# Two cross-attention layers, each followed by top-k routed experts

A Trainium2 kernel in Tile, and a series of changes to it. Each change is traced through the code, then its result is given.

The first loop over `s` pipelines layer 0: scores, softmax weights, division, projection, FFN and routing of 16 batches, woven from generators by `weave`, with the tensor engine's instructions kept in traced order. Rows are scattered by GpSimd DMAs into per-expert regions in DRAM, and `in_blocks` runs the experts over blocks of 256 rows. A second loop runs layer 1's attention and routing, where the tensor and vector engines keep traced order and `in_turn` adds order edges between GpSimd instructions. Tiles come from tagged pools with fixed slot counts, and data dependencies are tracked per tile, except where `declare_no_dep` releases pairs of scatters or accumulating DMAs.

## The inputs

The reference program's inputs, by name, type and shape:

~~~text
x: float32 [16, 100, 256]
ctx_1024: float32 [16, 361, 256]
g_xattn: float32 [2]
g_ffn: float32 [2]
L0_xattn_wq: float32 [256, 256]
L0_xattn_bq: float32 [256]
L0_xattn_wk: float32 [256, 256]
L0_xattn_bk: float32 [256]
L0_xattn_wv: float32 [256, 256]
L0_xattn_bv: float32 [256]
L0_xattn_wo: float32 [256, 256]
L0_xattn_bo: float32 [256]
L0_xattn_w1: float32 [256, 1024]
L0_xattn_b1: float32 [1024]
L0_xattn_w2: float32 [1024, 256]
L0_xattn_b2: float32 [256]
L0_xattn_g1: float32 [256]
L0_xattn_be1: float32 [256]
L0_xattn_g2: float32 [256]
L0_xattn_be2: float32 [256]
L0_ffn_gate_w: float32 [256, 8]
L0_ffn_gate_b: float32 [8]
L0_ffn_w1: float32 [8, 256, 512]
L0_ffn_b1: float32 [8, 512]
L0_ffn_w2: float32 [8, 256, 512]
L0_ffn_b2: float32 [8, 512]
L0_ffn_wg: float32 [8, 512, 512]
L0_ffn_bg: float32 [8, 512]
L0_ffn_w3: float32 [8, 512, 256]
L0_ffn_b3: float32 [8, 256]
L1_xattn_Wq_w: float32 [256, 256]
L1_xattn_Wq_b: float32 [256]
L1_xattn_Wk_w: float32 [256, 256]
L1_xattn_Wk_b: float32 [256]
L1_xattn_Wv_w: float32 [256, 256]
L1_xattn_Wv_b: float32 [256]
L1_xattn_Wo_w: float32 [256, 256]
L1_xattn_Wo_b: float32 [256]
L1_ffn_norm_scale: float32 [256]
L1_ffn_wg: float32 [256, 16]
L1_ffn_bg: float32 [16]
L1_ffn_w1: float32 [16, 256, 512]
L1_ffn_b1: float32 [16, 512]
L1_ffn_w2: float32 [16, 256, 256]
L1_ffn_b2: float32 [16, 256]
~~~

## The kernel

This version passes the check below. Parts that the changes do not touch are left out, as marked.

~~~python
from contextlib import ExitStack
import concourse.bass as bass
import concourse.tile as tile
from concourse import mybir
from concourse._compat import with_exitstack
F32 = mybir.dt.float32
I32 = mybir.dt.int32
SP = mybir.EngineType.SP
PE, DVE = mybir.EngineType.PE, mybir.EngineType.DVE
AF = mybir.ActivationFunctionType
ALU = mybir.AluOpType
AX = mybir.AxisListType
PSUM = bass.MemoryType.PSUM
P = 128
B, T, S, D = 16, 100, 361, 256
H, HD = 16, 16
GB = 2
GT = GB * T
PRE = [range(b, b + GB) for b in range(0, B, GB)]
POST = PRE[:-1] + [range(b, b + 1) for b in PRE[-1]]
QT = 4 * T
DFF0, DFF = 1024, 512
E0, K0 = 8, 2
E1, K1, I1 = 16, 4, 256
EPS = 1e-5
LIMIT, ALPHA = 7.0, 1.702
NTOK = B * T
BLK = 256
REGION = -(-NTOK // BLK) * BLK
def more_of(ne, k):
    return (NTOK * k - ne) // BLK
def likely_of(ne, k):
    return -(-(2 * NTOK * k - ne * BLK) // (2 * BLK))
NM0, NM1 = more_of(E0, K0), more_of(E1, K1)
NL0, NL1 = likely_of(E0, K0), likely_of(E1, K1)
KCH = [(0, 128), (128, 128), (256, S - 256)]
ROWS = ["bv0", "bo0", "b2", "g1", "be1", "g2", "be2", "bv1", "bo1", "ns"]
COLS = {}
# ... lines 39 to 43 left out
NCOLS = _at
NSMALL = 4 + E0 + E1
# ... lines 46 to 76 left out
):
    nc = tc.nc
    cp = ctx.enter_context(tc.tile_pool(name="const", bufs=1))
    wp = ctx.enter_context(tc.tile_pool(name="weights", bufs=2))
    xtp = ctx.enter_context(tc.tile_pool(name="xt", bufs=3))
    actp = ctx.enter_context(tc.tile_pool(name="act", bufs=6))
    tok = ctx.enter_context(tc.tile_pool(name="tok", bufs=8))
    sm = ctx.enter_context(tc.tile_pool(name="small", bufs=3))
    ps1 = ctx.enter_context(tc.tile_pool(name="ps1", bufs=4, space=PSUM))
    def big_ps(name):
        return ps2.tile([P, 2, 512], F32, tag="big", name=name)
    def one_ps(name):
        return ps1.tile([P, 512], F32, tag="one", name=name)
    def one_big(name):
        return ps2.tile([P, 2, BLK], F32, tag="big", name=name)
    def act(name):
        return actp.tile([P, 4, QT], F32, tag="act", name=name)
    def half(name):
        return actp.tile([P, 4, GT], F32, tag="half", bufs=4, name=name)
# ... lines 96 to 98 left out
    def attention_turn(n):
        nonlocal kvp, ps2
        turn.close()
        ps2 = turn.enter_context(
            tc.tile_pool(name=f"ps2a{n}", bufs=2 - n, space=PSUM, reuse_waits="tile")
        )
        kvp = turn.enter_context(tc.tile_pool(name=f"kv{n}", bufs=2, reuse_waits="tile"))
        vpads.clear()
        maxes.clear()
        for m in range(2 + n):
            v = kvp.tile([P, 3, H, 32], F32, tag=f"v{m}", bufs=1, name=f"v{n}_{m}")
# ... lines 110 to 113 left out
            if n == 0:
                t = kvp.tile([T, 4, 32], F32, tag=f"mx{m}", bufs=1, name=f"mx{m}")
                nc.gpsimd.memset(t, 0.0)
                maxes.append(t)
    def experts_turn(n):
        nonlocal blk, ps2
        turn.close()
        ps2 = turn.enter_context(tc.tile_pool(name=f"ps2e{n}", bufs=2, space=PSUM, reuse_waits="tile"))
        blk = turn.enter_context(tc.tile_pool(name=f"block{n}", bufs=3, reuse_waits="tile"))
    xall = cp.tile([T, B, D], F32, tag="x", name="x")
# ... lines 124 to 126 left out
    con = cp.tile([P, 2 * P + E0 * E0 + E1 * E1], F32, tag="con", name="con")
# ... lines 128 to 134 left out
    col = cp.tile([P, NCOLS], F32, tag="col", name="col")
    nc.gpsimd.dma_start(col, cols)
    row = cp.tile([P, len(ROWS), D], F32, tag="row", name="row")
    nc.gpsimd.dma_start(row, rows.partition_broadcast(P))
    small = cp.tile([P, NSMALL], F32, tag="smallrow", name="smallrow")
    nc.gpsimd.dma_start(small, smalls.partition_broadcast(P))
    eps = cp.tile([P, 1], F32, tag="eps", name="eps")
    nc.vector.memset(eps, EPS)
    def rw(name, n=T):
        return row[:n, ROWS.index(name), :]
    def cl(name, k):
        s, n = COLS[name]
        assert k < n
        return col[:, s + k : s + k + 1]
    def load_attn(wq, wk, wv, wo, layer):
        q = wp.tile([P, 2, 2 * D], F32, tag="w1", name=f"wq{layer}")
        nc.sync.dma_start(q, wq.rearrange("(c p) f -> p c f", p=P))
        k = wp.tile([P, 2, 2 * D], F32, tag="w2", name=f"wk{layer}")
        nc.sync.dma_start(k, wk.rearrange("(c p) f -> p c f", p=P))
        v = wp.tile([P, 2, D], F32, tag="w3", name=f"wv{layer}")
        nc.sync.dma_start(v, wv.rearrange("(c p) f -> p c f", p=P))
        o = wp.tile([P, 4, D], F32, tag="wo", name=f"wo{layer}", bufs=1)
        if wo is not None:
            nc.sync.dma_start(o, wo.rearrange("(c p) f -> p c f", p=P))
        return q, k, v, o
# ... lines 160 to 162 left out
    g0 = cp.tile([P, 2, E0], F32, tag="gate0", name="gate0")
    nc.gpsimd.dma_start(g0, gate0.rearrange("(c p) e -> p c e", p=P))
    g1 = cp.tile([P, 2, E1], F32, tag="gate1", name="gate1")
    nc.gpsimd.dma_start(g1, gate1.rearrange("(c p) e -> p c e", p=P))
    b3 = cp.tile([E0, D], F32, tag="b3", name="b3")
    nc.gpsimd.dma_start(b3, mb3)
    b2e = cp.tile([E1, D], F32, tag="b2e", name="b2e")
    nc.gpsimd.dma_start(b2e, eb2)
    tg = cp.tile([P, 4], F32, tag="tg", name="tg")
# ... lines 172 to 174 left out
    def counted(name, shape, pattern, base=0, channel=0):
        n = cp.tile(shape, I32, tag="counted", name=f"{name}_i")
        nc.gpsimd.iota(n, pattern=pattern, base=base, channel_multiplier=channel)
        f = cp.tile(shape, F32, tag=name, name=name)
        nc.gpsimd.tensor_copy(f, n)
        return f
# ... lines 181 to 186 left out
    ones = cp.tile([T, P], F32, tag="ones", name="ones")
    nc.gpsimd.memset(ones, 1.0)
    padrow = cp.tile([P, BLK // P, D + 1 + E1], F32, tag="padrow", name="padrow")
    nc.gpsimd.memset(padrow, 0.0)
    nc.gpsimd.tensor_copy(padrow[:, :, D], padid)
    class Experts:
        def __init__(self, layer, ne, k, nm, naccs):
            self.layer, self.ne, self.k, self.nm = layer, ne, k, nm
            self.width = D + 1 + ne
            self.rows = tc.dram_tile([ne * REGION + BLK, self.width], F32, name=f"rows{layer}")
            self.accs = [tc.dram_tile([NTOK + BLK, D], F32, name=f"acc{layer}_{n}") for n in range(naccs)]
            self.firsts = counted(f"firsts{layer}", [P, ne], [[REGION, ne]])
            self.masks = cp.tile([T, B, ne], F32, tag=f"masks{layer}", name=f"masks{layer}")
            self.scatters, self.seen = [], None
        def cleared(self, e):
            h = BLK // P
            pad = padrow[:, :, : self.width]
            n = REGION // BLK if e < self.ne else 1
            at = self.rows[e * REGION : e * REGION + n * BLK, :]
            at = at.rearrange("(r h p) c -> p h r c", p=P, h=h)
            for m in range(h):
                nc.sync.dma_start(at[:, m], pad[:, m, None, :].to_broadcast([P, n, self.width]))
        def zeroed(self):
            for acc in self.accs[1:]:
                to = acc[0:NTOK, :].rearrange("(r p) d -> p r d", p=64)
                nc.sync.dma_start(to, padrow[:64, 0, None, :D].to_broadcast([64, NTOK // 64, D]))
        def based(self, b):
            nc.sync.dma_start(self.accs[0][b * T : (b + 1) * T, :], xs[b])
        def sums(self, n, bs):
            return self.accs[n][bs.start * T : bs.stop * T, :].rearrange("(b t) d -> t b d", t=T)
        def noted(self, bs, name):
            t = sm.tile([T, GB, self.ne], F32, tag=f"seen{self.layer}", name=f"seen_{name}")
            for j, b in enumerate(bs):
                if b == 0:
                    nc.vector.memset(t[:, j, :], 0.0)
                else:
                    nc.vector.tensor_tensor(t[:, j, :], self.seen, self.masks[:, b - 1, :], ALU.add)
                self.seen = t[:, j, :]
            return t
        def placed(self, bs, seen, sel, name):
# ... lines 227 to 230 left out
            slot = pp[:T, : n * ne].rearrange("p (j e) -> p j e", j=n)
            nc.tensor.matmul(pp[:T, : n * ne], earlier, mask.rearrange(flat), start=True, stop=False)
            nc.tensor.matmul(
                pp[:T, : n * ne], ones[:, :T], seen[:, :n, :].rearrange(flat), start=False, stop=True
            )
            yield 0.6
# ... lines 237 to 241 left out
            toi = sm.tile([T, GB, k], I32, tag="toi", name=f"toi_{name}")
            nc.vector.tensor_copy(toi[:, :n, :], to)
            return toi
        def sent(self, b, row, gates, to):
            nc.scalar.copy(row[:, D : D + 1], tokid[:T, b : b + 1])
            nc.scalar.copy(row[:, D + 1 :], gates)
            for n in range(self.k):
                dma = nc.gpsimd.indirect_dma_start(
                    out=self.rows[:, :],
                    out_offset=bass.IndirectOffsetOnAxis(ap=to[:, n : n + 1], axis=0),
                    in_=row[:, :],
                    in_offset=None,
                )
                for other in self.scatters:
                    tc.declare_no_dep(dma.ins, other.ins, reason="no two tokens have one row")
                self.scatters.append(dma)
                yield dma
        def planned(self):
            ne, nm, layer = self.ne, self.nm, self.layer
            pc = one_ps(f"count{layer}")
            sums = sm.tile([T, ne], F32, tag="sums", bufs=1, name=f"sums{layer}")
            nc.vector.tensor_reduce(sums, self.masks.rearrange("p b e -> p e b"), AX.X, ALU.add)
            nc.tensor.matmul(pc[:, :ne], ones, sums, start=True, stop=True)
            cnt = blk.tile([P, ne], F32, tag="cnt", bufs=1, name=f"cnt{layer}")
            nc.vector.tensor_copy(cnt, pc[:, :ne])
            def work(name, *dims):
                n = 1
                for d in dims:
                    n *= d
                t = act(name).rearrange("p a q -> p (a q)")[:, :n]
                if len(dims) == 1:
                    return t
                return t.rearrange("p (a b) -> p a b", a=dims[0])
# ... lines 275 to 282 left out
            nblk = blk.tile([P, ne], F32, tag="nblk", bufs=1, name=f"nblk{layer}")
# ... lines 284 to 291 left out
            lo = blk.tile([P, ne], F32, tag="lo", bufs=1, name=f"lo{layer}")
            nc.vector.tensor_reduce(lo, w, AX.X, ALU.add)
            hi = blk.tile([P, ne], F32, tag="hi", bufs=1, name=f"hi{layer}")
            nc.vector.tensor_tensor(hi, lo, nblk, ALU.add)
            self.of = of = blk.tile([P, nm, ne], F32, tag=f"of{layer}", bufs=1, name=f"of{layer}")
# ... lines 297 to 302 left out
            tab = blk.tile([P, 2 * nm + 1], F32, tag=f"tab{layer}", bufs=1, name=f"tab{layer}")
# ... lines 304 to 310 left out
            some = blk.tile([P, nm], F32, tag="some", bufs=1, name=f"some{layer}")
# ... lines 312 to 316 left out
            self.tab = cp.tile([1, 2 * nm + 1], I32, tag=f"tabi{layer}", name=f"tabi{layer}")
            nc.vector.tensor_copy(self.tab, tab[0:1])
        def value(self, at, most, engines):
            return nc.values_load(
                self.tab[0:1, at : at + 1], engines=engines, min_val=0, max_val=most,
                skip_runtime_bounds_check_because="computed from counts: an expert, a row, a count of blocks",
            )
        def fetched(self, i):
            if i < self.ne:
                e, first = slice(i, i + 1), slice(i * REGION, i * REGION + BLK)
            else:
                n = i - self.ne
                e = bass.ds(self.value(n, self.ne - 1, [SP]), 1)
                first = bass.ds(self.value(self.nm + n, self.ne * REGION, [SP]), BLK)
            xg = blk.tile([P, 2, self.width], F32, tag="xg", bufs=4, name=f"xg{self.layer}_{i}")
# ... lines 332 to 334 left out
            for sent in self.scatters:
                tc.add_manual_dep(
                    got.ins, sent.ins.name,
                    mybir.DependencyInfo(mybir.DependencyClass.Sync, mybir.DependencyReason.DATA),
                    reason="a block's rows may come from any of them",
                )
            return e, xg
        def opened(self, i, xg):
# ... lines 343 to 345 left out
            else:
                w = blk.tile([P, 2, ne], F32, tag="wsel", name=f"wsel_{name}")
                of = self.of[:, i - ne, None, :].to_broadcast([P, 2, ne])
                nc.vector.tensor_tensor(w, xg[:, :, D + 1 :], of, ALU.mult)
                gt = blk.tile([P, 2], F32, tag="gt", name=f"bgt_{name}")
                nc.vector.tensor_reduce(gt, w, AX.X, ALU.add)
            ids = blk.tile([P, 2], I32, tag="ids", bufs=6, name=f"ids_{name}")
# ... lines 353 to 358 left out
            xt = blk.tile([P, 2, BLK], F32, tag="bxt", name=f"bxt_{name}")
            nc.scalar.copy(xt, pt.rearrange("p (c q) -> p c q", c=2))
            return xt, gt, ids
        def biases(self, i, names, nf):
# ... lines 363 to 367 left out
            w = blk.tile([P, ns, nf, ne], F32, tag="bsel", name=f"bsel{self.layer}_{i}")
            of = self.of[:, i - ne, None, None, :].to_broadcast([P, ns, nf, ne])
            nc.vector.tensor_tensor(w, every.rearrange("p s e f -> p s f e"), of, ALU.mult)
            t = blk.tile([P, ns, nf], F32, tag="bias", name=f"bias{self.layer}_{i}")
            nc.vector.tensor_reduce(t, w, AX.X, ALU.add)
            return lambda s, f: t[:, s, f : f + 1]
        def closed(self, i, py, gt, ids):
            name = f"{self.layer}_{i}"
            y = blk.tile([P, 2, D], F32, tag="by", bufs=6, name=f"by_{name}")
# ... lines 377 to 380 left out
            for h in range(2):
# ... lines 382 to 387 left out
                )
                for other in mine:
                    tc.declare_no_dep(added.ins, other.ins, reason="an expert has a token once")
                mine.append(added)
    def normed(tiles, name):
        n = len(tiles)
        st = sm.tile([T, n, 6], F32, tag="st", name=f"st_{name}")
        mv = sm.tile([T, n, 2], F32, tag="mv", name=f"mv_{name}")
        for j, t in enumerate(tiles):
            nc.vector.bn_stats(st[:, j, :], t)
            nc.vector.bn_aggr(mv[:, j, :], st[:, j, :])
        rs = sm.tile([T, n], F32, tag="rs", name=f"rs_{name}")
        nc.scalar.activation(rs, mv[:, :, 1], AF.Sqrt, bias=eps[:T])
        nc.vector.reciprocal(rs, rs)
        def write(j, to):
            nc.vector.tensor_scalar(
                to, tiles[j], mv[:, j, 0:1], rs[:, j : j + 1], ALU.subtract, ALU.mult
            )
        return write
    def transposed(t, xt, j, name):
        pt = one_ps(f"tr_{name}")
        ptv = pt[:, 0 : 2 * T].rearrange("p (c q) -> p c q", c=2)
        for c in range(2):
            nc.tensor.transpose(ptv[:, c, :], t[:, c * P : (c + 1) * P], ident[:T, :T])
        nc.scalar.copy(xt[:, :, j * T : (j + 1) * T], ptv)
    def queries(xt, wq, bias, name):
        qt = half(f"q_{name}")
        for c in range(4):
            ps = one_ps(f"qps_{name}_{c}")
            for hc in range(2):
                nc.tensor.matmul(
                    ps[:, :GT], wq[:, hc, c * P : (c + 1) * P], xt[:, hc, :], start=(hc == 0), stop=(hc == 1)
                )
            nc.scalar.activation(qt[:, c, :], ps[:, :GT], AF.Identity, bias=cl(bias, c))
            yield 0.8
        return qt
    def all_of(steps):
        while True:
            try:
                next(steps)
            except StopIteration as end:
                return end.value
    STOP = object()
    def weave_all(main, fills, loose, ratio):
        due = 0.0
        queue, parked = [*loose, *fills], []
        for t in main:
            queue, parked = parked + queue, []
            due += 4.0 if t is None else ratio * t
            while due > 0 and queue:
                t = next(queue[0], STOP)
                if t is STOP:
                    queue.pop(0)
                elif t is None:
                    parked.append(queue.pop(0))
                else:
                    due -= t
        rest = []
        for steps in parked + queue:
            if any(steps is f for f in fills):
                for _ in steps:
                    pass
            else:
                rest.append(steps)
        return rest
    def weave(main, fill, ratio, due=0.0):
        while due > 0:
            t = next(fill, STOP)
            if t is STOP:
                break
            due -= t or 0.0
        for t in main:
            due += ratio * t
            while due > 0:
                t = next(fill, STOP)
                if t is STOP:
                    break
                due -= t or 0.0
        for _ in fill:
            pass
    def context(b, name):
        cx = kvp.tile([P, 2, S], F32, tag="ctx", name=f"ctx_{name}")
        nc.sync.dma_start(cx, ctxT[b].rearrange("(c p) s -> p c s", p=P))
        return cx
    def keys_values(b, me, wk, wv, bk, bv, name):
        cx = me.pop("cx")
        me["kt"] = kt = kvp.tile([P, 4, S], F32, tag="kt", name=f"kt_{name}")
        for c in range(4):
            ps = one_ps(f"kps_{name}_{c}")
            for hc in range(2):
                nc.tensor.matmul(
                    ps[:, :S], wk[:, hc, c * P : (c + 1) * P], cx[:, hc, :], start=(hc == 0), stop=(hc == 1)
                )
            nc.scalar.activation(kt[:, c, :], ps[:, :S], AF.Identity, bias=cl(bk, c))
            yield 1.2
        me["vp"] = vp = vpads[b % len(vpads)]
        for kc, (k0, kn) in enumerate(KCH):
            ps = one_ps(f"vps_{name}_{kc}")
            for hc in range(2):
                nc.tensor.matmul(
                    ps[:kn, :D], cx[:, hc, k0 : k0 + kn], wv[:, hc, :], start=(hc == 0), stop=(hc == 1)
                )
            nc.vector.tensor_tensor(
                vp[:kn, kc, :, 0:HD],
                ps[:kn, :D].rearrange("p (h d) -> p h d", h=H),
                rw(bv, kn).rearrange("p (h d) -> p h d", h=H),
                ALU.add,
            )
            yield 0.85
    def scores(kt, q, kc, name):
        k0, kn = KCH[kc]
        ps = [big_ps(f"sc_{name}_{kc}_{pr}") for pr in range(2)]
        for c in range(4):
            for i in range(4):
                r = 32 * i
                nc.tensor.matmul(
                    ps[i // 2][:kn, i % 2, c * T : (c + 1) * T],
                    kt[r : r + 32, c, k0 : k0 + kn],
                    q[r : r + 32, c, :],
                    start=True,
                    stop=True,
                )
        return ps
# ... lines 511 to 525 left out
    def projected(ct, wo, name):
        ps = one_ps(f"op_{name}")
        for c in range(4):
            nc.tensor.matmul(
                ps[:T, :D], ct[:, c * T : (c + 1) * T], wo[:, c, :], start=(c == 0), stop=(c == 3)
            )
        return ps[:T, :D]
    def routed(ex, g, xt, gw, bias0, gate):
        ne, k, name = ex.ne, ex.k, f"{ex.layer}_{g}"
        bs = POST[g]
        n = len(bs)
        pl, pe = one_ps(f"lg_{name}"), one_ps(f"eq_{name}")
        def part(i):
            return pl[:T, i * n * ne : (i + 1) * n * ne].rearrange("p (j e) -> p j e", j=n)
        lg, ex_lg, rank = part(0), part(1), part(2)
        for j in range(n):
            for hc in range(2):
                nc.tensor.matmul(
                    lg[:, j, :], xt[:, hc, j * T : (j + 1) * T], gw[:, hc, :], start=(hc == 0), stop=False
                )
            nc.tensor.matmul(
                lg[:, j, :], ones[0:1, :T], small[0:1, bias0 : bias0 + ne], start=False, stop=True
            )
        full = [T, n, ne, ne]
        own = sm.tile([T, GB, ne], F32, tag="own", bufs=2, name=f"own_{name}")[:, :n]
        nc.scalar.copy(own, lg)
        yield 1.7
        yield None
        other = lg[:, :, None, :].to_broadcast(full)
        own = own[:, :, :, None].to_broadcast(full)
        first = before[ne][:T].rearrange("p (e f) -> p e f", e=ne)[:, None, :, :].to_broadcast(full)
        eq = pe[:T, : n * ne * ne].rearrange("p (j e f) -> p j e f", j=n, e=ne)
        ab = sm.tile([T, GB, ne, ne], F32, tag="cmp", bufs=1, name=f"cmp_{name}")[:, :n]
        nc.vector.tensor_tensor(ab, other, own, ALU.is_gt)
        nc.vector.tensor_tensor(eq, other, own, ALU.is_equal)
        nc.vector.tensor_tensor(eq, eq, first, ALU.mult)
        nc.vector.tensor_tensor(ab, ab, eq, ALU.add)
# ... lines 563 to 566 left out
        sel = sm.tile([T, GB, k, ne], F32, tag="sel", bufs=2, name=f"sel_{name}")[:, :n]
# ... lines 568 to 573 left out
        top = sm.tile([T, GB], F32, tag="top", name=f"top_{name}")[:, :n]
# ... lines 575 to 581 left out
        gates = sm.tile([T, GB, ne], F32, tag="gates", name=f"gates_{name}")[:, :n]
# ... lines 583 to 586 left out
    def add_biases(gates, bias, ne, g, name):
        pt = one_ps(f"gt_{name}")
        bs = POST[g]
        n = len(bs)
        for j in range(n):
            nc.tensor.transpose(pt[:ne, j * T : (j + 1) * T], gates[:, j, :], ident[:T, :T])
        gt = sm.tile([E1, GT], F32, tag="gt", name=f"gt_{name}", bufs=2)
# ... lines 594 to 596 left out
        for j in range(n):
            xb = xs[bs[j]]
            ps = one_ps(f"gb_{name}_{j}")
            nc.tensor.matmul(
                ps[:T, :D], gt[:ne, j * T : (j + 1) * T], bias[:ne, :], start=True, stop=True
            )
            nc.vector.tensor_tensor(xb, ps[:T, :D], xb, ALU.add)
            yield 0.5
    ex0 = Experts(0, E0, K0, NM0, 1)
    ex1 = Experts(1, E1, K1, NM1, 2)
    def in_blocks(ex, likely, load, opens, work):
        def run(blocks):
# ... lines 609 to 632 left out
    w1 = wp.tile([P, 2, DFF0], F32, tag="wg", name="fw1")
    nc.sync.dma_start(w1, fw1.rearrange("(c p) f -> p c f", p=P))
    w2 = wp.tile([P, DFF0 // P, D], F32, tag="wg", name="fw2")
# ... lines 636 to 639 left out
    def prepare0(g):
        bs = PRE[g]
        write = normed([xs[b] for b in bs], f"a0_{g}")
        for j, b in enumerate(bs):
            xns[b] = t = tok.tile([T, D], F32, tag="xn", bufs=8, name=f"xn0_{b}")
            write(j, t)
    def start0(g):
        xt = xtp.tile([P, 2, GT], F32, tag="xt", name=f"xt0_{g}")
        for j, b in enumerate(PRE[g]):
            transposed(xns[b], xt, j, f"a0_{b}")
            nc.gpsimd.tensor_tensor(xns[b], xns[b], rw("bo0"), ALU.add)
            nc.gpsimd.tensor_tensor(xs[b], xs[b], rw("be2"), ALU.add)
            yield 0.4
        qts[g] = yield from queries(xt, wq, "bq0", f"0_{g}")
    def query(b):
        return qts[b // GB][:, :, b % GB * T : (b % GB + 1) * T]
    def maxima0(b):
        name, me = f"0_{b}", at[b]
        kt, q, mx = me["kt"], query(b), maxes[b % 2]
        for c in range(4):
            ps = [big_ps(f"mx_{name}_{c}_{pr}") for pr in range(2)]
            for i in range(4):
                r = 32 * i
                nc.tensor.matmul(
                    ps[i // 2][:T, i % 2, :S], q[r : r + 32, c, :], kt[r : r + 32, c, :], start=True, stop=True
                )
            for pr in range(2):
                nc.vector.tensor_reduce(
                    mx[:, 2 * pr : 2 * pr + 2, HD + c], ps[pr][:T, :, :S], AX.X, ALU.max
                )
            yield 1.0
    def lowered0(b):
        name, me = f"0_{b}", at[b]
        pm = one_ps(f"mt_{name}")
        nc.tensor.transpose(pm[:, :T], maxes[b % 2].rearrange("p i r -> p (i r)"), ident[:T, :T])
        me["qf"] = qf = kvp.tile([P, 4, T], F32, tag="qf", name=f"qf_{name}")
        nc.vector.tensor_tensor(qf, query(b), pm[:, None, :T].to_broadcast([P, 4, T]), ALU.subtract)
        yield 0.2
    def scores0(b):
        name, me = f"0_{b}", at[b]
        me["es"] = es = []
        for kc, (_, kn) in enumerate(KCH):
            e = act(f"e_{name}_{kc}")
            ps = scores(me["kt"], me["qf"], kc, name)
            for pr in range(2):
                nc.scalar.activation(
                    e[:kn, 2 * pr : 2 * pr + 2, :], ps[pr][:kn, :, :QT], AF.Exp, scale=HD**-0.5
                )
            yield 1.0
            es.append(e)
    def weighted0(b):
        name, me = f"0_{b}", at[b]
        po = yield from weighted(me["es"], me["vp"], name)
        me["ct"] = ct = kvp.tile([P, QT], F32, tag="ct", name=f"ct_{name}")
        nc.scalar.copy(ct, po[:, :QT])
    def divided0(b):
        name, ct = f"0_{b}", at[b]["ct"]
        pd = one_ps(f"den_{name}")
        nc.tensor.matmul(pd[:, :QT], spread, ct, start=True, stop=True)
        rd = kvp.tile([P, 4, T], F32, tag="qf", name=f"rd_{name}")
        rd = rd.rearrange("p c q -> p (c q)")
        nc.vector.reciprocal(rd, pd[:, :QT])
        nc.vector.tensor_tensor(ct, ct, rd, ALU.mult)
        yield 0.7
    def projected0(b):
        pj = projected(at[b]["ct"], wo, f"0_{b}")
        nc.vector.tensor_tensor(xns[b], pj, xns[b], ALU.add)
        at[b] = None
        yield 1.7
    ffns, routes = {}, {}
    def normalised0(g):
        bs = POST[g]
        write = normed([xns[b] for b in bs], f"b0_{g}")
        hiddens[g] = ys = []
        for j, b in enumerate(bs):
            y = tok.tile([T, D], F32, tag="y", bufs=5, name=f"y0_{b}")
            write(j, y)
            nc.gpsimd.tensor_tensor(y, y, rw("g1"), ALU.mult)
            nc.gpsimd.tensor_tensor(y, y, rw("be1"), ALU.add)
            ys.append(y)
    def hidden0(g):
        ys = hiddens.pop(g)
        yt = xtp.tile([P, 2, GT], F32, tag="xt", name=f"yt0_{g}")
        n = len(ys)
        for j in range(n):
            transposed(ys[j], yt, j, f"b0_{POST[g][j]}")
            nc.gpsimd.tensor_tensor(ys[j], ys[j], rw("b2"), ALU.add)
            yield 0.4
# ... lines 728 to 741 left out
    def ffn0(g):
        bs = POST[g]
        ys, hs = ffns.pop(g)
        for j, b in enumerate(bs):
            ps = one_ps(f"f0_{b}")
# ... lines 747 to 756 left out
            nc.vector.tensor_tensor(ys[j], ps[:T, :D], ys[j], ALU.add)
        write = normed(ys, f"c0_{g}")
        for j, b in enumerate(bs):
            write(j, ys[j])
            nc.gpsimd.tensor_tensor(ys[j], ys[j], rw("g2"), ALU.mult)
            nc.gpsimd.tensor_tensor(xs[b], xs[b], ys[j], ALU.add)
        write = normed([xs[b] for b in bs], f"m0_{g}")
        routes[g] = rows = []
        for j, b in enumerate(bs):
            t = tok.tile([T, ex0.width], F32, tag="xr", bufs=6, name=f"xr0_{b}")
            write(j, t[:, :D])
            rows.append(t)
    def route0(g):
        rows = routes[g]
        xt = xtp.tile([P, 2, GT], F32, tag="xt", name=f"xt1_{g}")
        for j, b in enumerate(POST[g]):
            transposed(rows[j], xt, j, f"m0_{b}")
            yield 0.4
        routes[g] = rows, *(yield from routed(ex0, g, xt, g0, 4, 2))
    def send0(g):
        bs = POST[g]
        rows, gates, sel, seen = routes.pop(g)
        toi = yield from ex0.placed(bs, seen, sel, f"0_{g}")
        for j, b in enumerate(bs):
            for _ in ex0.sent(b, rows[j], gates[:, j, :], toi[:, j, :]):
                pass
        yield from add_biases(gates, b3, E0, g, f"m0_{g}")
        for b in bs:
            ex0.based(b)
    def chain(*steps):
        for n in steps:
            yield from n
    def turn_of(groups, n, steps, s):
        for g, bs in enumerate(groups):
            if bs[-1] + n == s:
                return steps(g)
        return None
    with tc.manual_schedule(engines={PE}):
# ... lines 795 to 798 left out
        for s in range(B + 6):
            first, second, fill1, fill2 = [], [], [], []
            if s + 1 < B:
                at[s + 1]["cx"] = context(s + 1, f"0_{s + 1}")
            for n in (2 * s, 2 * s + 1):
                if n < E0:
                    ex0.cleared(n)
                elif n < E0 + E1:
                    ex1.cleared(n - E0)
            if s == E0 // 2:
                ex0.cleared(E0)
                ex1.cleared(E1)
                ex0.zeroed()
                ex1.zeroed()
            if 0 <= s - 1 < B:
                first.append(scores0(s - 1))
            if 0 <= s - 2 < B - 1:
                fill1.append(divided0(s - 2))
            if s < B:
                fill1.append(keys_values(s, at[s], wk, wv, "bk0", "bv0", f"0_{s}"))
            if 0 <= s - 2 < B:
                fill1.append(projected0(s - 2))
            weave(chain(*first), chain(*fill1), 3.0, 0.7)
            if s < B:
                second.append(maxima0(s))
            if 0 <= s - 1 < B:
                second.append(weighted0(s - 1))
            if s == B:
                second.append(divided0(s - 1))
            if s < B:
                second.append(lowered0(s))
            turn_of(POST, 2, normalised0, s)
            turn_of(PRE, -4, prepare0, s)
            fill2 = [
                turn_of(POST, 3, ffn0, s),
                turn_of(POST, 5, send0, s),
                turn_of(PRE, -2, start0, s),
                turn_of(POST, 4, route0, s),
                turn_of(POST, 2, hidden0, s),
            ]
            weave(chain(*second), chain(*filter(None, fill2)), 2.2)
    experts_turn(0)
    NF = DFF // P
    m0 = [{} for _ in range(E0 + NM0)]
    def load0(i):
        one, m0[i]["xg"] = ex0.fetched(i)
        w1 = wp.tile([P, 2, DFF], F32, tag="w1", name=f"mw1_{i}")
        nc.sync.dma_start(w1, mw1[one].rearrange("o (c p) f -> p (o c) f", p=P))
        w2 = wp.tile([P, 2, DFF], F32, tag="w2", name=f"mw2_{i}")
        nc.sync.dma_start(w2, mw2[one].rearrange("o (c p) f -> p (o c) f", p=P))
        wg = wp.tile([P, NF, DFF], F32, tag="wg", name=f"mwg_{i}")
        nc.sync.dma_start(wg, mwg[one].rearrange("o (c p) f -> p (o c) f", p=P))
        w3 = wp.tile([P, NF, D], F32, tag="w3", name=f"mw3_{i}")
        nc.sync.dma_start(w3, mw3[one].rearrange("o (c p) f -> p (o c) f", p=P))
        m0[i]["w"] = w1, w2, wg, w3
    def open0(i):
        me = m0[i]
        me["xt"], me["gt"], me["ids"] = ex0.opened(i, me["xg"])
        me["bias"] = ex0.biases(i, ("m1", "m2", "mg"), NF)
    def in0(i):
        me = m0[i]
# ... lines 860 to 891 left out
    def out0(i):
# ... lines 893 to 895 left out
        for h in range(2):
            for k in range(NF):
# ... lines 898 to 903 left out
                )
        ex0.closed(i, ps, me["gt"], me["ids"])
        m0[i] = None
    in_blocks(ex0, NL0, load0, open0, (in0, mid0, out0))
    for bs in (slice(0, 2), slice(2, 4), slice(4, 8), slice(8, 12), slice(12, 16)):
        nc.sync.dma_start(xall[:, bs, :], ex0.sums(0, bs))
    attention_turn(1)
    wq, wk, wv, wo = load_attn(wq1, wk1, wv1, None, 1)
# ... lines 912 to 914 left out
    def packed(w, name):
        t = kvp.tile([P, 2, D], F32, tag=name, bufs=1, name=name)
        nc.gpsimd.tensor_copy(
            t.rearrange("p c (h d) -> p c h d", d=HD), w.rearrange("p c (h r) -> p c h r", r=32)[:, :, :, 0:HD]
        )
        return t
    wq, wk = packed(wq, "wq_16"), packed(wk, "wk_16")
    bias1 = kvp.tile([P, 2, 2], F32, tag="bias1", bufs=1, name="bias1")
# ... lines 923 to 928 left out
    which = kvp.tile([P, 2], I32, tag="which", bufs=1, name="which")
    nc.gpsimd.iota(which, pattern=[[HD, 2]], base=0, channel_multiplier=1)
    nc.vector.tensor_scalar(which, which, HD, None, ALU.bitwise_and)
    mine = kvp.tile([P, 2], F32, tag="mine", bufs=1, name="mine")
    nc.vector.tensor_scalar(mine, which, 0.0, None, ALU.is_equal)
    bias_q = kvp.tile([P, 2, 2], F32, tag="bias_q", bufs=1, name="bias_q")
# ... lines 935 to 938 left out
    def scaled(to, t, by, plus):
        nc.scalar.activation(to, t, AF.Identity, bias=plus, scale=by)
    def norms1(post, pre):
        outs = [] if post is None else POST[post]
        ins = [] if pre is None else PRE[pre]
        no, ni = len(outs), len(ins)
        name = f"{post}_{pre}"
        st = sm.tile([T, 2 * GB, 6], F32, tag="st1", name=f"st1_{name}")
        mv = sm.tile([T, 2 * GB, 2], F32, tag="mv1", name=f"mv1_{name}")
        for j, b in enumerate([*outs, *ins]):
            nc.vector.bn_stats(st[:, j, :], xs[b])
            nc.vector.bn_aggr(mv[:, j, :], st[:, j, :])
        rs = sm.tile([T, 3 * GB], F32, tag="rs1", name=f"rs1_{name}")
# ... lines 952 to 957 left out
        nb = sm.tile([T, 3 * GB], F32, tag="nb1", name=f"nb1_{name}")
        if no:
            nc.vector.scalar_tensor_tensor(nb[:, 0:no], mv[:, 0:no, 0], -1.0, rs[:, 0:no], ALU.mult, ALU.mult)
        nc.vector.scalar_tensor_tensor(
            nb[:, no : 2 * no + ni], mv[:, : no + ni, 0], -1.0, rs[:, no : 2 * no + ni], ALU.mult, ALU.mult
        )
        if no:
            by = sm.tile([T, 2, GB], F32, tag="by1", name=f"by1_{name}")
            nc.vector.tensor_scalar(by[:, 0, :no], rs[:, no : 2 * no], tg[:T, 3:4], 1.0, ALU.mult, ALU.add)
            nc.vector.tensor_scalar(by[:, 1, :no], nb[:, no : 2 * no], tg[:T, 3:4], None, ALU.mult)
            routes[post] = ns = []
            for j, b in enumerate(outs):
                t = tok.tile([T, ex1.width], F32, tag="xr", bufs=6, name=f"xr1_{b}")
                scaled(t[:, :D], xs[b], rs[:, j : j + 1], nb[:, j : j + 1])
                in_turn(nc.gpsimd.tensor_tensor(t[:, :D], t[:, :D], rw("ns"), ALU.mult))
                scaled(xs[b], xs[b], by[:, 0, j : j + 1], by[:, 1, j : j + 1])
                ns.append(t)
        if ni:
            starts[pre] = ts = []
            for j, b in enumerate(ins, 2 * no):
                t = tok.tile([T, D], F32, tag="xn", bufs=8, name=f"xn2_{b}")
                scaled(t, xs[b], rs[:, j : j + 1], nb[:, j : j + 1])
                in_turn(nc.gpsimd.tensor_tensor(xs[b], xs[b], rw("bo1"), ALU.add))
                ts.append(t)
    def start1(g):
        xt = xtp.tile([P, 2, GT], F32, tag="xt", name=f"xt2_{g}")
        for j, t in enumerate(starts.pop(g)):
            transposed(t, xt, j, f"a1_{PRE[g][j]}")
            yield 0.5
# ... lines 987 to 998 left out
    def keys_values1(b):
        name, me = f"1_{b}", at[b]
        cx = me.pop("cx")
        me["kt"] = kt = kvp.tile([P, 2, S], F32, tag="kt", name=f"kt_{name}")
        for c in range(2):
# ... lines 1004 to 1009 left out
        for kc, (k0, kn) in enumerate(KCH):
            ps = one_ps(f"vps_{name}_{kc}")
            for hc in range(2):
                nc.tensor.matmul(
                    ps[:kn, :D], cx[:, hc, k0 : k0 + kn], wv[:, hc, :], start=(hc == 0), stop=False
                )
            nc.tensor.matmul(ps[:kn, :D], ones[0:1, :kn], rw("bv1", 1), start=False, stop=True)
            nc.scalar.copy(
                vp[:kn, kc].rearrange("p (j a) (t d) -> p j (a t) d", a=2, t=2)[:, :, 0:4:3, :],
                ps[:kn, :D].rearrange("p (j a d) -> p j a d", a=2, d=HD),
            )
            yield 1.75
    tails, sending, pooled = [], [], []
    def in_turn(inst, scatter=False):
        for other in pooled[:1] if scatter else pooled:
            tc.add_manual_dep(
                inst.ins, other.ins.name,
                mybir.DependencyInfo(mybir.DependencyClass.NoSync, mybir.DependencyReason.SCHED_ONLY),
                reason="the order of GpSimd's work",
            )
        if not scatter:
            pooled.clear()
        pooled.append(inst)
    def send_some(most):
        while sending and most:
            dma = next(sending[0], None)
            if dma is None:
                sending.pop(0)
            else:
                in_turn(dma, scatter=True)
                most -= 1
    def softmax_tail(b, e, t, kn, name):
        hs = sm.tile([P, T], F32, tag="hs", name=f"hs_{name}")
        nc.vector.tensor_reduce(
            hs[:kn], t[:kn].rearrange("p r (q x) -> p q r x", x=4), AX.XY, ALU.add
        )
        nc.vector.reciprocal(hs[:kn], hs[:kn])
        ev = e[:kn].rearrange("p r (q x) -> p r q x", x=4)
        in_turn(nc.gpsimd.tensor_tensor(ev, ev, hs[:kn, None, :, None].to_broadcast([kn, 4, T, 4]), ALU.mult))
    def scores1(b):
        name, me = f"1_{b}", at[b]
# ... lines 1051 to 1053 left out
        for kc, (k0, kn) in enumerate(KCH):
            ps = ps2.tile([P, 4, 512], F32, tag="four", name=f"sc_{name}_{kc}")
            for c in range(2):
                for r in range(4):
                    lo = 32 * r
                    nc.tensor.matmul(
                        ps[:kn, r, 2 * c * T : 2 * (c + 1) * T].rearrange("p (a q) -> p a q", a=2),
                        kt[lo : lo + 32, c, k0 : k0 + kn],
                        qt[lo : lo + 32, :, c, q0 : q0 + T],
                        start=True,
                        stop=True,
                    )
            mm = sm.tile([P, T], F32, tag="mm", name=f"mm_{name}_{kc}")
# ... lines 1067 to 1078 left out
            if kc != 2:
                t = sm.tile([P, 2, QT], F32, tag="pairs", bufs=2, name=f"pairs_{name}_{kc}")
                in_turn(nc.gpsimd.tensor_tensor(t[:kn], e[:kn, 0:2, :], e[:kn, 2:4, :], ALU.add))
            while tails:
                softmax_tail(*tails.pop())
            tails.append((b, e, t, kn, f"{name}_{kc}"))
            es.append(e)
            send_some(2 if kc == 2 else 1)
            yield 6.0
    def weighted1(b):
        name, me = f"1_{b}", at[b]
        while tails and tails[0][0] == b:
            softmax_tail(*tails.pop())
        es, vp = me["es"], me["vp"]
        po = one_ps(f"av_{name}")
# ... lines 1094 to 1105 left out
        me["ct"] = ct = kvp.tile([P, 2, T], F32, tag="ct", name=f"ct_{name}")
        nc.scalar.copy(ct, po[:, : 2 * T].rearrange("p (c q) -> p c q", c=2))
    def projected1(b):
        ct, ps = at[b]["ct"], one_ps(f"op_1_{b}")
        for c in range(2):
            nc.tensor.matmul(ps[:T, :D], ct[:, c, :], wo[:, c, :], start=(c == 0), stop=(c == 1))
        nc.vector.scalar_tensor_tensor(xs[b], ps[:T, :D], tg[:T, 1:2], xs[b], ALU.mult, ALU.add)
        at[b] = None
        yield 1.1
    def route1(g):
        while g not in routes:
            yield None
        rows = routes[g]
        xt = xtp.tile([P, 2, GT], F32, tag="xt", name=f"xt3_{g}")
        for j, b in enumerate(POST[g]):
            transposed(rows[j], xt, j, f"m1_{b}")
            yield 0.5
        yield None
        routes[g] = rows, *(yield from routed(ex1, g, xt, g1, 4 + E0, 3))
    def send1(g):
        bs = POST[g]
        while len(routes[g]) != 4:
            yield None
        rows, gates, sel, seen = routes.pop(g)
        toi = yield from ex1.placed(bs, seen, sel, f"1_{g}")
        for j, b in enumerate(bs):
            sending.append(ex1.sent(b, rows[j], gates[:, j, :], toi[:, j, :]))
        yield from add_biases(gates, b2e, E1, g, f"m1_{g}")
        for b in bs:
            ex1.based(b)
    with tc.manual_schedule(engines={PE, DVE}):
        at[0]["cx"] = context(0, "1_0")
# ... lines 1138 to 1142 left out
        for s in range(B + 4):
            main, fills = [], []
            norms = turn_of(POST, 2, lambda g: (g,), s), turn_of(PRE, -4, lambda g: (g,), s)
            norms = norms1(*((g or (None,))[0] for g in norms)) if any(norms) else None
            loose += filter(None, [turn_of(POST, 3, route1, s), turn_of(POST, 4, send1, s)])
            if s < B:
                main.append(scores1(s))
                if 0 <= s - 2 < B:
                    fills.append(projected1(s - 2))
                if s + 1 < B:
                    at[s + 1]["cx"] = context(s + 1, f"1_{s + 1}")
                    fills.append(keys_values1(s + 1))
                fills += [turn_of(PRE, -2, start1, s), norms]
                if 0 <= s - 1 < B:
                    fills.append(weighted1(s - 1))
            else:
                if s - 2 < B:
                    main.append(projected1(s - 2))
# ... lines 1161 to 1171 left out
    def load1(i):
        one, m1[i]["xg"] = ex1.fetched(i)
        w1 = wp.tile([P, 2, 2, I1], F32, tag="w1", name=f"ew1_{i}")
        nc.sync.dma_start(w1, ew1[one].rearrange("o (c p) a f -> p (o c) a f", p=P))
        w2 = wp.tile([P, 2, D], F32, tag="w3", name=f"ew2_{i}")
        nc.sync.dma_start(w2, ew2[one].rearrange("o (c p) f -> p (o c) f", p=P))
        m1[i]["w"] = w1, w2
    def open1(i):
        me = m1[i]
        me["xt"], me["gt"], me["ids"] = ex1.opened(i, me["xg"])
        me["bias"] = ex1.biases(i, ("ea", "eb"), 2)
    def in1(i):
        me = m1[i]
# ... lines 1185 to 1209 left out
    def out1(i):
        me = m1[i]
        ps = one_ps(f"ey_{i}")
        for h in range(2):
            for k in range(2):
# ... lines 1215 to 1220 left out
                )
        ex1.closed(i, ps, me["gt"], me["ids"])
        m1[i] = None
    in_blocks(ex1, NL1, load1, open1, (in1, out1))
    quarters = [slice(b, b + 4) for b in range(0, B, 4)]
    parts = []
    for n, bs in enumerate(quarters):
        t = act(f"part_{n}").rearrange("p a q -> p (a q)")[:T, : 4 * D].rearrange("p (b d) -> p b d", d=D)
        nc.sync.dma_start(t, ex1.sums(1, bs))
        parts.append(t)
    for bs in quarters:
        nc.sync.dma_start(xall[:, bs, :], ex1.sums(0, bs))
    for t, bs in zip(parts, quarters):
        nc.vector.tensor_tensor(xall[:, bs, :], xall[:, bs, :], t, ALU.add)
# ... lines 1235 to 1239 left out
    def headed(w):
        r = np.zeros((*w.shape[:-1], H, 32), f)
        r[..., :HD] = w.reshape(*w.shape[:-1], H, HD)
        return r.reshape(*w.shape[:-1], H * 32)
    def column(v):
        return v.reshape(-1, P).T
    def key_bias(v):
        r = column(headed(v)).copy()
        for c in range(4):
            r[HD + c :: 32, c] = 1.0
        return r
# ... lines 1251 to 1295 left out
def kernel(**inputs):
    import numpy as np
    import concourse.bacc as bacc
    from concourse.bass_utils import run_bass_kernel_spmd
    nc = bacc.Bacc("TRN2", target_bir_lowering=False, num_devices=1)
    arrays, args = {}, []
    for name, v in _arrays(inputs).items():
        v = np.ascontiguousarray(v)
        arrays[f"in_{name}"] = v
        args.append(nc.dram_tensor(f"in_{name}", v.shape, mybir.dt.from_np(v.dtype), kind="ExternalInput").ap())
    args.append(nc.dram_tensor("out_x", (B, T, D), F32, kind="ExternalOutput").ap())
# ... lines 1307 to 1311 left out
~~~

## The check

Each version is built for the chip and then run in the instruction-level simulator with its race detector on. The run must end, and the outputs must be finite and agree with the reference within bounds. A version can fail by a data race (a PSUM bank conflict among them), a semaphore race, a deadlock, NaN or inf, wrong values, a read of memory that it has not written, or a refusal by the build. The simulator fills memory that was never written with NaN and refuses most reads of bytes that still belong to an earlier tile. Tile gives a tile its slot at its first write; tiles of one tag take their slots in the order in which the code first writes them, while other ready work may be reordered; a deadlock over slots is found when the kernel is built.

## Change 1, to the kernel above

~~~diff
--- before.py
+++ after.py
@@ -1027,8 +1027,6 @@
                 mybir.DependencyInfo(mybir.DependencyClass.NoSync, mybir.DependencyReason.SCHED_ONLY),
                 reason="the order of GpSimd's work",
             )
-        if not scatter:
-            pooled.clear()
         pooled.append(inst)
     def send_some(most):
         while sending and most:
~~~

The change stops `in_turn` from clearing `pooled`, so a scatter takes its order edge from the first instruction ever pooled and any other instruction takes one from every earlier instruction. Two things are to be checked: whether each scatter in `send_some` remains ordered after whatever writes its `row` and `toi`, and whether the added edges form no cycle with the waits for `xr` slots.

`sent` issues each scatter with `in_=row[:, :]` and `ap=to[:, n : n + 1]`. Those reads are tracked against the two `nc.scalar.copy` writes, the `rw("ns")` multiply and the copy into `toi`; `declare_no_dep` names only pairs of scatters. The edges of `in_turn` are `NoSync` and `SCHED_ONLY`, so they never carried this data, and each scatter still waits for its row and indices.

`scores1(0)` pools its `pairs` add at `s == 0`, and `send1` first enters `loose` at `s == 5`. So `pooled[0]` is an early non-scatter, and a scatter's edge leads to no multiply on a later `xr` tile. With `bufs=6`, batch 14's tile follows batch 8's: `norms1` writes it at `s == 16`, and `send1` for batch 8 enters at `s == 13`.

A non-scatter already followed every earlier pooled instruction, through the previous non-scatter and the scatters since. The longer list spells out that same order, and scatters only lose constraints, so no new edge can close a circle with a slot wait.

Verdict: it passes the check.

Result: the version passed the check.

## Change 2, to the kernel above

~~~diff
--- before.py
+++ after.py
@@ -812,7 +812,7 @@
                 ex1.zeroed()
             if 0 <= s - 1 < B:
                 first.append(scores0(s - 1))
-            if 0 <= s - 2 < B - 1:
+            if 0 <= s - 2 < B:
                 fill1.append(divided0(s - 2))
             if s < B:
                 fill1.append(keys_values(s, at[s], wk, wv, "bk0", "bv0", f"0_{s}"))
~~~

The change widens the condition in the first-layer loop, so `divided0(B - 1)` is also put in `fill1` at `s == B + 1`, besides the call at `s == B`. Two things are to be checked: whether `at[B - 1]["ct"]` is still held when that call runs ahead of `projected0`, and whether a division of a `ct` already divided leaves its values as they were.

At `s == B`, `second` holds `weighted0(15)` and then `divided0(15)`. At `s == B + 1`, `first` is empty and `fill1` is `divided0(15)` followed by `projected0(15)`. `weave` starts with `due` 0.7, which the `yield 0.7` of `divided0` uses up; the closing `for _ in fill` then runs `projected0`. `at[b] = None` stands in `projected0` after its read, so `ct` is held for the second division.

`pd` is computed from `spread` and `ct` alone, so each head's sum of weights, L, lies among the rows of `ct`. `keys_values` fills only `0:HD` of a head's 32 columns with values, which leaves the others for that sum. `reciprocal` takes all 128 rows of `pd`, and `nc.vector.tensor_tensor(ct, ct, rd, ALU.mult)` scales all 128 rows of `ct`, the sum's own row included.

The fill of `spread` is not printed; by its name and the 128-row multiply it hands every row of a head that L, so after the first division the sum's row holds L · (1/L) = 1. The second `pd` is therefore 1, its reciprocal is 1, and `ct` keeps its values to fp32 rounding.

Verdict: it passes the check.

Result: the version passed the check.

## Change 3, to the kernel above

~~~diff
--- before.py
+++ after.py
@@ -816,6 +816,10 @@
                 fill1.append(divided0(s - 2))
             if s < B:
                 fill1.append(keys_values(s, at[s], wk, wv, "bk0", "bv0", f"0_{s}"))
+            early = None
+            if s == B + 1:
+                early = turn_of(POST, 3, ffn0, s)
+                fill1.append(early)
             if 0 <= s - 2 < B:
                 fill1.append(projected0(s - 2))
             weave(chain(*first), chain(*fill1), 3.0, 0.7)
@@ -823,14 +827,12 @@
                 second.append(maxima0(s))
             if 0 <= s - 1 < B:
                 second.append(weighted0(s - 1))
-            if s == B:
-                second.append(divided0(s - 1))
             if s < B:
                 second.append(lowered0(s))
             turn_of(POST, 2, normalised0, s)
             turn_of(PRE, -4, prepare0, s)
             fill2 = [
-                turn_of(POST, 3, ffn0, s),
+                early or turn_of(POST, 3, ffn0, s),
                 turn_of(POST, 5, send0, s),
                 turn_of(PRE, -2, start0, s),
                 turn_of(POST, 4, route0, s),
~~~

The change drops the `divided0` call at `s == B` and, at `s == B + 1`, places that step's `ffn0` in `fill1` ahead of `projected0`, listing the same generator again in `fill2`. Two things are to be checked: whether every batch's `ct`, the last included, is divided before `projected0` reads it, and whether `early` runs once, after `hidden0` has filled `ffns[g]`.

`divided0(s - 2)` joins `fill1` under `0 <= s - 2 < B - 1`. With B = 16 that covers batches 0 to 14, at `s` 2 to 16, each ahead of `projected0` in the same list. Batch 15 had its division from the call at `s == B`, which the diff removes. At `s == 16`, `weighted0(15)` copies `po` into `ct`; at `s == 17`, 15 < 15 is false, so `fill1` holds only `early` and `projected0(15)`.

`early` is `ffn0(7)`, since `POST[7]` is batch 14 and 14 + 3 = 17. `hidden0(7)` was drained at `s == 16`. The first `weave` exhausts `early`; a generator is truthy, so `fill2` lists the same empty one. It runs once and touches batch 14 only.

The break is at the first place. `projected0(15)` contracts `wo` with sums that were never divided by their head's total of `AF.Exp` weights, and adds them to `xns[15]`. `normalised0(8)` reads that row, so batch 15 carries wrong values onward.

Verdict: it gives wrong values.

Result: the version gave wrong values.

~~~text
output 0 (16, 100, 256): relative error 2.142e-01 (under 2e-2 is asked for); farthest at (15, 24, 209): -104.60446166992188 for 135.45828247070312
~~~
